# A change to a kernel

A Trainium2 kernel in raw Bass. Each change is traced through the code before it is run; then its result is given, and at the end why.

## The inputs

From the reference program:

~~~python
kernel_name = 'mk_adaln_d1_jaxref_r4_e1a56e'
~~~

The reference program's inputs, by name, type and shape:

~~~text
L0_attn_x: float32 [4, 2048, 256]
L0_attn_w_qkv: float32 [256, 768]
L0_attn_w_proj: float32 [256, 256]
L0_attn_b_proj: float32 [256]
L0_ffn_gate_w: float32 [8, 256]
L0_ffn_w_gate: float32 [8, 256, 352]
L0_ffn_w_up: float32 [8, 256, 352]
L0_ffn_w_down: float32 [8, 352, 256]
L0_ffn_sw_gate: float32 [256, 704]
L0_ffn_sw_up: float32 [256, 704]
L0_ffn_sw_down: float32 [704, 256]
L0_c: float32 [4, 256]
L0_wmod: float32 [256, 1536]
~~~

## The kernel

This version passes the check below. Parts that the changes do not touch are left out, as marked.

~~~python
from collections import namedtuple
from contextlib import ExitStack
import numpy as np
import concourse.bass as bass
from concourse import mybir
F32 = mybir.dt.float32
BF16 = mybir.dt.bfloat16
F32R = mybir.dt.float32r
U32 = mybir.dt.uint32
ALU = mybir.AluOpType
ACT = mybir.ActivationFunctionType
AX = mybir.AxisListType
ds = bass.ds
P = 128
B, S, D = 4, 2048, 256
DC = D // P
H, HD = 16, 16
HALF = HD // 2
ST = 512
TPS = ST // P
SPB = S // ST
# ... lines 22 to 28 left out
MAIN = 3
HEAD_ROWS = ((0, 16, 32, 48, 64, 80), (64, 80, 96, 16, 32, 48))
SHIFT_ROW = (96, 112)
MAX_BASE = (0, 64)
# ... lines 33 to 44 left out
TOPK = 2
NST = B * SPB
# ... lines 47 to 56 left out
def block_kernel(nc, x, w_qkv, w_proj, b_proj, gate_w, w_gate, w_up, w_down, sw_gate, sw_up, sw_down,
# ... lines 58 to 77 left out
    with ExitStack() as whole:
        def keep(name, shape, dt):
            return whole.enter_context(nc.sbuf_tensor(name, shape, dt))
        C = dict(
            ident=keep("ident", [P, P], F32), ident_b=keep("ident_b", [P, P], BF16),
            mod_t=keep("mod_t", [P, len(MOD_CHUNKS), B], F32),
            ga=keep("ga", [P, B, D], F32), gb=keep("gb", [P, 2 * B, D], F32),
# ... lines 85 to 100 left out
def stand_alone(eng, held):
    eng.sem_inc(held, 1)
def setup_stage(nc, C, ident_dram, cond, wmod, gate_w):
    with ExitStack() as ctx:
        def sb(name, shape, dt=F32):
            return ctx.enter_context(nc.sbuf_tensor(name, shape, dt))
        def sem(name):
            return ctx.enter_context(nc.semaphore(name))
# ... lines 109 to 144 left out
        def _(v):
            v.wait_ge(exp_done, 1)
            v.tensor_scalar(c_den[:, :], c_exp[:, :], 1.0, None, ALU.add).then_inc(dve, 1)
# ... lines 148 to 150 left out
            v.tensor_tensor(c_silu[:, :], c_row[:, :], c_inv[:, :], ALU.mult).then_inc(dve, 1)
# ... lines 152 to 156 left out
            v.tensor_copy(c_rep[:, :, :], c_t[:, :, :].rearrange("p c b -> p (c b)").unsqueeze(2)
                          .to_broadcast([P, DC * B, P])).then_inc(c_t_done, 1)
# ... lines 159 to 164 left out
            v.tensor_scalar(sign[:, :, :, :], ps_g[:, :, :, :], 0.0, 2.0, ALU.is_ge, ALU.mult).then_inc(dve, 1)
            v.tensor_scalar(minus[:, :, :, :], ps_g[:, :, :, :], -1.0, None, ALU.mult).then_inc(dve, 1)
# ... lines 167 to 172 left out
                v.scalar_tensor_tensor(C["ga"][:, b, :], sign[:, b, 0, :], -1.0, mag[:, b, 0, :], ALU.add, ALU.mult)
# ... lines 174 to 177 left out
            v.tensor_copy(C["sb"][:, :, :], ps_g[:, :, 0, :])
# ... lines 179 to 203 left out
def qkv_stage(nc, C, x_flat, w_qkv, cos_dram, sin_dram, qk_dram, v_dram):
# ... lines 205 to 222 left out
    with ExitStack() as ctx:
        def sb(name, shape, dt=F32):
            return ctx.enter_context(nc.sbuf_tensor(name, shape, dt))
        def ps(name, shape, dt=F32):
            return ctx.enter_context(nc.psum_tensor(name, shape, dt))
        def sem(name):
            return ctx.enter_context(nc.semaphore(name))
# ... lines 230 to 233 left out
        x_in = sb("x_in", [P, SPB, TPS, D])
# ... lines 235 to 251 left out
        held = sem("p1_held")
        consts = sem("p1_consts")
        x_loaded = [sem(f"p1_x_loaded{i}") for i in range(SPB)]
# ... lines 255 to 258 left out
        pool_own = sem("p1_pool_own")
# ... lines 260 to 277 left out
        def _(sp):
# ... lines 279 to 315 left out
            for slot in range(2):
                sp.wait_ge(qk_stored[slot], 16 * QK_DMAS * (NST // 2 + 1))
                sp.wait_ge(v_stored[slot], 16 * V_DMAS * (NST // 2 + 1))
        @block.gpsimd
        def _(pool):
            pool.memset(v_out[:, :, :, :, :].rearrange("p a t h w -> p (a t h w)"), 0.0).then_inc(pool_own, 1)
            pool.wait_ge(pool_own, 1)
            pool.memset(v_out[:, :, :, :, HD:HD + 1].rearrange("p a t h w -> p (a t h) w"), 1.0).then_inc(const_init, 1)
            pool.memset(power[:, :], -0.5).then_inc(pool_own, 1)
            pool.wait_ge(pool_own, 2)
            pool.sem_inc(sum_done, TPS)
            pool.sem_inc(part3, TPS)
            def rstds(u):
                pool.wait_ge(stat_done, u + 1)
                stand_alone(pool, held)
                pool.tensor_scalar(var[:, :], mv[:, :, 1], EPS, None, ALU.add).then_inc(pool_own, 1)
                pool.wait_ge(pool_own, u + 3)
                pool.tensor_tensor(rstd[:, :], var[:, :], power[:, :], ALU.pow).then_inc(rstd_done, 1)
            def add(u, t):
# ... lines 335 to 337 left out
                pool.tensor_tensor(qk[:, t, :], rot_c[:, t, :], rot_s[:, t, :], ALU.add).then_inc(sum_done, 1)
# ... lines 339 to 353 left out
        def _(v):
            v.sem_inc(x_read, SPB)
            v.sem_inc(rope_done, TPS)
            v.sem_inc(rest_done, 2)
            def stat(u, slot, turn):
                v.wait_ge(x_loaded[slot], turn * 16)
# ... lines 360 to 375 left out
            def rope(u, t, tile):
# ... lines 377 to 384 left out
                v.tensor_tensor(s[:, :, 0:HALF], src[:, :, HALF:HD],
                                sin[:, tile, 0:HALF].unsqueeze(1).to_broadcast([P, G, HALF]), ALU.mult)
                v.tensor_tensor(s[:, :, HALF:HD], src[:, :, 0:HALF],
                                sin[:, tile, HALF:HD].unsqueeze(1).to_broadcast([P, G, HALF]), ALU.mult) \
# ... lines 389 to 395 left out
            def run(b, s, more, tile):
                for t in range(TPS):
                    if tile(t, 0):
                        rope(b * SPB + s, t, s * TPS + t)
                    if t == 0 and more:
                        stat(b * SPB + s + 1, (s + 1) % SPB, b + ((s + 1) // SPB + 1))
# ... lines 402 to 404 left out
                    if t == 1 and more:
                        normalise(b * SPB + s + 1, (s + 1) % 2, (s + 1) % SPB)
# ... lines 407 to 409 left out
        def _(act):
            act.sem_inc(ht_done, 2)
            act.sem_inc(v_done, 2)
            def modulate(u, slot, b):
                for c in range(DC):
                    act.wait_ge(ht_turned, u * DC + (c + 1))
                    stand_alone(act, held)
                    act.activation(h_t[:, slot, c, :], ps_ht[:, c, :], ACT.Identity,
                                   bias=mod_t[:, M_SA + c, ds(b, 1)], scale=mod_t[:, M_CA + c, ds(b, 1)]) \
                        .then_inc(ht_done, 1)
            def take_v(u, t, slot, turn):
                if t == 0:
                    act.wait_ge(v_stored[slot], turn * (16 * V_DMAS))
# ... lines 423 to 425 left out
            def first(u, t, slot, turn):
                if t == 0:
                    act.wait_ge(qk_stored[slot], turn * (16 * QK_DMAS))
# ... lines 429 to 435 left out
            def run(b, s, more, tile):
                for t in range(TPS):
                    if t == 2 and more:
                        modulate(b * SPB + s + 1, (s + 1) % 2, b + (s + 1) // SPB)
                    if tile(t, 0):
                        take_v(b * SPB + s, t, s % 2, b * 2 + (s // 2 + 1))
# ... lines 442 to 449 left out
        def _(pe):
# ... lines 451 to 479 left out
            def run(b, s, more, tile):
                for t in range(TPS):
                    if tile(t, 0):
                        products(b * SPB + s, t, s % 2)
# ... lines 484 to 486 left out
                    if t == 2 and more:
                        turn_h(b * SPB + s + 1, (s + 1) % 2)
            pe.wait_ge(consts, 16 * 3)
            steps_of(run, pe)
def attention_stage(nc, C, qk_dram, v_dram, o_dram):
    MROWS = 2
    NQ = SPB
# ... lines 494 to 523 left out
    def with_late():
        return UNITS[:LATE_END + 1 + LATE_LAG] + [["turn late"]] + UNITS[LATE_END + 1 + LATE_LAG:]
    def work(unit):
        return sum((what.w * what.n if isinstance(what, Piece) else P) + P for what in unit)
    def plan_of(first, maxima):
# ... lines 529 to 535 left out
        out[1].append(["turn rest"])
# ... lines 537 to 539 left out
        if not first:
            out[7].append([("turn o", -1, NQ - 1)])
        for k, u in enumerate(LAST_OF[:-1]):
            out[2 * (u + 2) + 1].append([("turn o", 0, k)])
# ... lines 544 to 566 left out
    with ExitStack() as ctx:
        def sb(name, shape, dt=F32):
            return ctx.enter_context(nc.sbuf_tensor(name, shape, dt))
        def ps(name, shape, dt=F32):
            return ctx.enter_context(nc.psum_tensor(name, shape, dt))
        def sem(name):
            return ctx.enter_context(nc.semaphore(name))
# ... lines 574 to 584 left out
        o_t = sb("o_t", [P, 2, ST])
# ... lines 586 to 590 left out
        held = sem("p2_held")
        init = sem("p2_init")
        blank = sem("p2_blank")
        pool_own = sem("p2_pool_own")
# ... lines 595 to 612 left out
        def _(sp):
            def load_region(g, slot, r):
                cols = slice(r * ST, (r + 1) * ST)
                for stack, side, which in ((k_st, 1, KPART), (q_st, 0, QPART)):
                    for odd in range(2):
                        for row, part in zip(HEAD_ROWS[odd], which):
                            src = qk_dram[ds(g, 1), side, part, :, cols].rearrange("o (a z d) t -> d z (o a) t", d=HD, z=2)
                            sp.dma_start(stack[row:row + HD, slot, odd, :, cols], src[:, odd, :, :]) \
                                .then_inc(qk_in[slot][r], 16)
            def load_v(g, slot):
                for r in range(NQ):
                    sp.dma_start(vs[:, slot, r * TPS:(r + 1) * TPS, :],
                                 v_dram[ds(g * S + r * ST, ST), :].rearrange("(n p) w -> p n w", p=P)) \
# ... lines 626 to 634 left out
            def store_o(g, k):
                sp.wait_ge(o_done, g * NQ + (k + 1 + 2))
                row = g * S + (NQ - 1 - k) * ST
                sp.dma_start(o_dram[ds(row, ST), :].rearrange("(t p) d -> p t d", p=P),
# ... lines 639 to 657 left out
            for slot in range(2):
                if slot == 1:
                    sp.wait_ge(pool_own, 3)
# ... lines 661 to 677 left out
        def _(pool):
            pool.memset(k_st[96:P, 1, :, :, :].rearrange("p z a t -> p (z a t)"), 1.0).then_inc(pool_own, 1)
            for n, stack in enumerate((k_st, q_st)):
                pool.memset(stack[0:HD, 1, 1, :, :].rearrange("p a t -> p (a t)"), 0.0).then_inc(pool_own, 1)
            pool.wait_ge(pool_own, 3)
            pool.memset(mask_qk[:, :, :], 0.0).then_inc(pool_own, 1)
            pool.memset(piece_rest[:, :, :, :].rearrange("p h n k -> p (h n k)"), LOWEST).then_inc(init, 1)
            pool.memset(piece_late[:, :, :, :].rearrange("p h n k -> p (h n k)"), LOWEST).then_inc(init, 1)
            pool.wait_ge(pool_own, 4)
            pool.affine_select(out=mask_qk[:, :, :], in_=mask_qk[:, :, :], compare_op=ALU.is_ge, fill=NEG, base=0,
                               pattern=[[0, HG], [-1, P]], channel_multiplier=1).then_inc(init, 1)
            with pool.Fori(0, GROUPS) as g:
                for u in DIAGONAL:
                    j = POSITIONS[u][1] - TPS * POSITIONS[u][0]
                    for pair in range(2):
                        pool.wait_ge(exp_done, g * STEPS + (2 * u + pair + 1 + 2))
                        stand_alone(pool, held)
# ... lines 695 to 698 left out
        def _(act):
            act.sem_inc(exp_done, 2)
            act.sem_inc(o_copied, 1)
            def copy_o(g, k):
                act.wait_ge(pv_done, g * NPOS + (LAST_OF[k] + 1 + PSLOTS))
                act.wait_ge(o_done, g * NQ + (k + 1))
                act.activation(o_t[:, k % 2, :], ps_o[:, :], ACT.Copy).then_inc(o_copied, 1)
# ... lines 706 to 723 left out
        def _(v):
# ... lines 725 to 750 left out
            def divide(g, k, count, bank, turn):
# ... lines 752 to 755 left out
                v.wait_ge(o_stored[k % 2], turn)
                v.tensor_tensor(o_out[:, k % 2, :, :], flat[:, :, 0:HD],
                                o_inv[:, k % 2, :].unsqueeze(2).to_broadcast([P, TPS * HG, HD]), ALU.mult) \
# ... lines 759 to 761 left out
            def item(what, g, gm, count, bank, stored):
                if what == "turn rest":
                    cut(gm - 1, 1, count, bank, stored[1])
                elif what == "turn late":
                    cut(gm, 0, count, bank, stored[0])
                elif isinstance(what, Piece):
# ... lines 768 to 799 left out
        def _(pe):
# ... lines 801 to 803 left out
            def turn_max(gm, l, bank):
                pe.wait_ge(max_own, gm * 2 + (l + 1))
                stand_alone(pe, held)
                pe.transpose(ps_m[0:COUNT[l][0], bank, 0:P], nmax[l][:, :], ident[:, :]).then_inc(m_done, 1)
            def turn_o(g, k, bank):
                pe.wait_ge(o_copied, g * NQ + (k + 1 + 1))
                for t in range(TPS):
                    last = pe.transpose(ps_m[:, bank, t * P:(t + 1) * P], o_t[:, k % 2, t * P:(t + 1) * P], ident[:, :])
                last.then_inc(m_done, 1)
            def piece(what, bank, slot, turn):
                qi, col, k0, w, h, n = what
                if what in FIRST_OF:
                    pe.wait_ge(qk_in[slot][FIRST_OF[what]], turn * (16 * LOADS))
                for i in range(n):
                    z, a = (h + i) % 2, (h + i) // 2
                    rows = slice(MAX_BASE[z], MAX_BASE[z] + MAIN * HD) if n == 1 else slice(0, SHIFT_ROW[z])
                    last = pe.matmul(ps_m[:, bank, i * w:(i + 1) * w], q_st[rows, slot, z, a, qi * P:(qi + 1) * P],
                                     k_st[rows, slot, z, a, k0:k0 + w], start=(i == 0),
# ... lines 822 to 826 left out
            def item(what, g, gm, bank, slot, turn):
                if what == "turn rest":
                    turn_max(gm - 1, 1, bank)
                elif what == "turn late":
                    turn_max(gm, 0, bank)
                elif isinstance(what, Piece):
                    piece(what, bank, slot, turn)
                else:
                    turn_o(g + what[1], what[2], bank)
            def scores(g, u, slot, pair):
# ... lines 837 to 839 left out
                for hh in range(2):
                    h = 2 * pair + hh
                    rows = SHIFT_ROW[h % 2] + MROWS
                    last = pe.matmul(ps_s[:, pair, hh, j * P:ST],
                                     k_st[0:rows, slot, h % 2, h // 2, kc * P:(kc + 1) * P],
                                     q_st[0:rows, slot, h % 2, h // 2, qt * ST + j * P:(qt + 1) * ST],
# ... lines 846 to 903 left out
def middle_stage(nc, C, o_dram, x_flat, w_proj, b_proj, iota_dram, x1_dram, h2_dram,
                 rows_dram, steps_dram, plan_dram):
    FIRST, LAST = -4, NST
    RSLOTS = 4
    def steps_of(run, engine):
        def within(u):
            return lambda k: 0 <= u + k < NST
        for u in range(FIRST, SPB):
            run(u // SPB, u % SPB, within(u))
        with engine.Fori(1, B - 1) as b:
            for s in range(SPB):
                run(b, s, lambda k: True)
        for u in range((B - 1) * SPB, LAST + 1):
            run(u // SPB, u % SPB, within(u))
    with ExitStack() as ctx:
        def sb(name, shape, dt=F32):
            return ctx.enter_context(nc.sbuf_tensor(name, shape, dt))
        def ps(name, shape, dt=F32):
            return ctx.enter_context(nc.psum_tensor(name, shape, dt))
        def sem(name):
            return ctx.enter_context(nc.semaphore(name))
        ident, ga, gate_t, sb_row, cb_row = (C[k] for k in ("ident", "ga", "gate_t", "sb", "cb"))
        count, plan = C["count"], C["plan"]
        wp = sb("wp", [P, DC, D])
        bp = sb("bp", [P, D])
        bga = sb("bga", [P, B, D])
        iota = sb("iota", [P, TPS, E])
# ... lines 931 to 938 stand in the diff
        var = sb("var3", [P, TPS])
        power = sb("power3", [P, TPS])
        rstd = sb("rstd3", [P, TPS])
        xn = sb("xn3", [P, TPS, D])
        scaled = sb("scaled", [P, TPS, D])
        rows = sb("rows", [P, RSLOTS, TPS, D])
# ... lines 945 to 952 left out
        which = sb("which", [P, TPS, 8], U32)
# ... lines 954 to 957 left out
        hit = sb("hit", [P, TOPK, TPS, E])
# ... lines 959 to 962 left out
        placed = sb("placed", [P, TOPK, TPS, E])
        rank = sb("rank", [P, TOPK, TPS])
        totals = sb("totals", [P, E])
        at_f = sb("at_f", [P, TOPK, TPS])
        at = sb("at", [P, RSLOTS, TOPK * TPS], U32)
# ... lines 968 to 980 left out
        mine = sb("mine", [P, NST * TOPK * TPS, E])
        made_f = sb("made_f", [P, NST * TOPK * TPS])
        zeros = sb("zeros", [P, TPS, D])
        ps_o = ps("ps_o3", [P, DC, ST])
        ps_p = ps("ps_p", [P, TPS, D])
        ps_h = ps("ps_h", [P, DC, ST])
        ps_l = ps("ps_l", [P, TPS, E])
        ps_rank = ps("ps_rank", [P, TPS + 1, E])
        ps_r, ps_all = ps_rank[:, 0:TPS, :], ps_rank[:, TPS, :]
        held = sem("p3_held")
# ... lines 991 to 1000 stand in the diff
        stat_done = sem("p3_stat")
        pool_own = sem("p3_pool_own")
        rstd_done = sem("p3_rstd")
        turned = sem("p3_turned")
        h2_done = sem("p3_h2")
# ... lines 1006 to 1009 left out
        route = sem("p3_route")
        init = sem("p3_init")
        scale_done = sem("p3_scale")
        rows_done = sem("p3_rows")
        chosen_done = sem("p3_chosen")
        ranked = sem("p3_ranked")
# ... lines 1016 to 1022 stand in the diff
        zeroed = sem("p3_zeroed")
        step_done = sem("p3_step")
        planned = sem("p3_planned")
        padded = sem("p3_padded")
# ... lines 1027 to 1032 stand in the diff
            sp.dma_start(wp[:, :, :], w_proj.rearrange("(c p) n -> p c n", p=P)).then_inc(consts, 16)
            sp.dma_start(bp[:, :], b_proj.rearrange("(o d) -> o d", o=1).to_broadcast([P, D])).then_inc(consts, 16)
# ... lines 1035 to 1041 stand in the diff
                                 .rearrange("(t p) d -> p t d", p=P)).then_inc(in_done[slot], 16)
                sp.dma_start(x_in[:, slot, :, :], x_flat[ds(u * ST, ST), :].rearrange("(t p) d -> p t d", p=P)) \
                    .then_inc(in_done[slot], 16)
            def run(b, s, has):
                u = b * SPB + s
# ... lines 1047 to 1053 stand in the diff
                    sp.wait_ge(h2_done, u * DC + (2 * DC + 2))
                    sp.dma_start(h2_dram[ds((u + 1) * P, P), :], h2[:, (s + 1) % 2, :, :].rearrange("p c t -> p (c t)")) \
                        .then_inc(h2_stored[(s + 1) % 2], 16)
            for slot in range(2):
                sp.sem_inc(x1_stored[slot], 16)
# ... lines 1059 to 1065 left out
            for e in range(E):
                row = sp.value_load(pad_at[0:1, e:e + 1], min_val=0, max_val=E * REGION - ST)
                sp.dma_start(rows_dram[ds(row, ST), :].rearrange("(t p) d -> p t d", p=P), zeros[:, :, :]) \
                    .then_inc(padded, 16)
            sp.wait_ge(padded, 16 * E)
            for slot in range(2):
                sp.wait_ge(x1_stored[slot], 16 * (NST // 2 + 1))
                sp.wait_ge(h2_stored[slot], 16 * (NST // 2 + 1))
        @block.gpsimd
        def _(pool):
            pool.memset(zeros[:, :, :].rearrange("p t d -> p (t d)"), 0.0).then_inc(zeroed, 1)
# ... lines 1077 to 1088 stand in the diff
            pool.wait_ge(init, 3)
            pool.affine_select(out=strict[:, :], in_=strict[:, :], compare_op=ALU.is_ge, fill=0.0, base=-1,
# ... lines 1091 to 1128 stand in the diff
            act.sem_inc(h2_done, 2)
            def run(b, s, has):
                u = b * SPB + s
                if has(3):
                    act.wait_ge(ot_read, u + 4)
                    act.wait_ge(o_read, u + 4 + 2)
                    for c in range(DC):
                        act.activation(o_t[:, (s + 1) % 2, c, :], ps_o[:, c, :], ACT.Copy).then_inc(ot_done, 1)
                if has(0):
                    act.wait_ge(lmax_done, u + 1)
                    act.activation(ex[:, :, :], lg[:, :, :], ACT.Exp).then_inc(ex_done, 1)
                if has(1):
                    act.wait_ge(h2_stored[(s + 1) % 2], b * 32 + (16 * ((s + 1) // 2) + 16))
                    for c in range(DC):
                        act.wait_ge(turned, u * DC + (c + 1 + DC))
                        act.activation(h2[:, (s + 1) % 2, c, :], ps_h[:, c, :], ACT.Copy).then_inc(h2_done, 1)
# ... lines 1145 to 1162 stand in the diff
                v.wait_ge(dve_own, u + 1)
                stand_alone(v, held)
                for t in range(TPS):
                    last = v.bn_aggr(mv[:, t, :], stats[:, t, :])
                last.then_inc(stat_done, 1)
            def normalise(u, slot, rslot, b):
                v.wait_ge(rstd_done, u + 1)
                for t in range(TPS):
                    last = v.tensor_scalar(xn[:, t, :], x1[:, slot, t, :], mv[:, t, 0:1], rstd[:, t:t + 1],
                                           ALU.subtract, ALU.mult)
                last.then_inc(x1_read, 1)
                v.wait_ge(x1_read, u + 1 + 2)
# ... lines 1175 to 1181 stand in the diff
                n = [0]
                def step(ins):
                    n[0] += 1
                    ins.then_inc(locate_own, 1)
                    v.wait_ge(locate_own, u * LOCATE + n[0])
                v.wait_ge(ranked, u + 1)
                v.tensor_copy(totals[:, :], ps_all[:, :])
                step(v.tensor_tensor(place[:, :, :], ps_r, count[:, :].unsqueeze(1).to_broadcast([P, TPS, E]), ALU.add))
                for i in range(TOPK):
                    last = v.tensor_tensor(placed[:, i, :, :], hit[:, i, :, :], place[:, :, :], ALU.mult)
                step(last)
                v.tensor_tensor(count[:, :], totals[:, :], count[:, :], ALU.add)
                step(v.tensor_reduce(rank[:, :, :], placed[:, :, :, :], AX.X, ALU.add))
                v.tensor_copy(C["rank"][:, ds(u * TOPK, TOPK), :], rank[:, :, :])
                v.tensor_copy(C["which"][:, ds(u * TOPK, TOPK), :],
                              which_f[:, :, 0:TOPK].rearrange("p t i -> p i t"))
                step(v.scalar_tensor_tensor(at_f[:, :, :], which_f[:, :, 0:TOPK].rearrange("p t i -> p i t"),
                                            float(REGION), rank[:, :, :], ALU.mult, ALU.add))
                assert n[0] == LOCATE
                v.tensor_copy(at[:, rslot, :], at_f[:, :, :].rearrange("p i t -> p (i t)")).then_inc(at_done, 1)
# ... lines 1202 to 1207 left out
            def choose(u):
# ... lines 1209 to 1214 left out
                step(v.tensor_reduce(z[:, :], ex[:, :, :], AX.X, ALU.add))
                step(v.reciprocal(rz[:, :], z[:, :]))
                step(v.tensor_tensor(sc[:, :, :], ex[:, :, :], wide(rz[:, :]), ALU.mult))
                stand_alone(v, held)
# ... lines 1219 to 1221 left out
                stand_alone(v, held)
# ... lines 1223 to 1226 left out
                step(v.tensor_tensor(s2[:, :], best[:, :, 0], best[:, :, 1], ALU.add))
                step(v.tensor_scalar(s2[:, :], s2[:, :], 1e-20, None, ALU.add))
                step(v.reciprocal(r2[:, :], s2[:, :]))
                v.scalar_tensor_tensor(w2[:, :, :], best[:, :, 0:2], ROUTE_SCALE, wide(r2[:, :], 2), ALU.mult, ALU.mult)
                for i in range(TOPK):
                    last = v.tensor_tensor(hit[:, i, :, :], iota[:, :, :], wide(which_f[:, :, i]), ALU.is_equal)
                step(last)
                step(v.tensor_copy(C["weight"][:, ds(u * TPS, TPS), :], w2[:, :, :]))
                v.tensor_tensor(chosen[:, :, :], hit[:, 0, :, :], hit[:, 1, :, :], ALU.add).then_inc(chosen_done, 1)
                assert n[0] == ROUTE
# ... lines 1237 to 1243 stand in the diff
                    locate(u - 1, (s - 1) % RSLOTS)
                if has(0):
                    less_maximum(u)
                if has(1):
                    normalise(u + 1, (s + 1) % 2, (s + 1) % RSLOTS, b + (s + 1) // SPB)
# ... lines 1249 to 1254 stand in the diff
            def step(ins):
                n[0] += 1
                ins.then_inc(step_done, 1)
                v.wait_ge(step_done, n[0])
            def each(a):
                return a.unsqueeze(1).to_broadcast([P, NB, E])
            v.wait_ge(tables_in, 32)
            step(v.tensor_tensor(over[:, :, :], count[:, :].unsqueeze(2).to_broadcast([P, E, MOST]), steps[:, :, :],
                                 ALU.is_gt))
            step(v.tensor_reduce(blocks[:, :], over[:, :, :], AX.X, ALU.add))
            step(v.tensor_copy(ends[:, 0, :], blocks[:, :]))
            for k in range(3):
                by = 1 << k
                v.tensor_copy(ends[:, k + 1, 0:by], ends[:, k, 0:by])
                step(v.tensor_tensor(ends[:, k + 1, by:E], ends[:, k, by:E], ends[:, k, 0:E - by], ALU.add))
            end = ends[:, 3, :]
            step(v.tensor_tensor(start[:, :], end, blocks[:, :], ALU.subtract))
            step(v.tensor_scalar(start_row[:, :], start[:, :], float(ST), None, ALU.mult))
# ... lines 1273 to 1276 left out
            v.tensor_tensor(row_e[:, 0, :, :], row_e[:, 0, :, :], inside[:, :, :], ALU.mult)
            step(v.tensor_tensor(row_e[:, 1, :, :], tables[:, 2, :, :], inside[:, :, :], ALU.mult))
            step(v.tensor_reduce(plan_f[:, :, :], row_e[:, :, :, :], AX.X, ALU.add))
            v.tensor_tensor(pad_f[:, :], tables[:, 1, 0, :], count[:, :], ALU.add)
            step(v.tensor_copy(plan[:, :, :], plan_f[:, :, :]))
            v.tensor_copy(pad_at[:, :], pad_f[:, :]).then_inc(planned, 1)
            every = [P, NST * TOPK * TPS, E]
            flat = "p a t -> p (a t)"
            step(v.tensor_tensor(mine[:, :, :], C["which"][:, :, :].rearrange(flat).unsqueeze(2).to_broadcast(every),
                                 tables[:, 2, 0, :].unsqueeze(1).to_broadcast(every), ALU.is_equal))
            step(v.tensor_tensor(mine[:, :, :], mine[:, :, :], start_row[:, :].unsqueeze(1).to_broadcast(every),
                                 ALU.mult))
            step(v.tensor_reduce(made_f[:, :], mine[:, :, :], AX.X, ALU.add))
            step(v.tensor_tensor(made_f[:, :], made_f[:, :], C["rank"][:, :, :].rearrange(flat), ALU.add))
            v.tensor_copy(C["made_at"][:, :, :].rearrange(flat), made_f[:, :])
        @block.tensor
# ... lines 1293 to 1299 stand in the diff
                    for t in range(TPS):
# ... lines 1301 to 1311 stand in the diff
                pe.wait_ge(h2_done, u * DC + DC)
                for c in range(DC):
                    for t in range(TPS):
                        last = pe.transpose(ps_h[:, c, t * P:(t + 1) * P], rows[:, rslot, t, c * P:(c + 1) * P], ident[:, :])
                    last.then_inc(turned, 1)
# ... lines 1317 to 1328 left out
                        last = pe.matmul(ps_rank[:, t, :], lhs[:, :], chosen[:, tile, :], start=(i == 0),
                                         stop=(i == len(terms) - 1))
                last.then_inc(ranked, 1)
            def run(b, s, has):
                u = b * SPB + s
# ... lines 1334 to 1344 stand in the diff
    full = F // P
    WDMAS = 2 * DC + 2
    with ExitStack() as ctx:
        def sb(name, shape, dt=F32):
            return ctx.enter_context(nc.sbuf_tensor(name, shape, dt))
        def ps(name, shape, dt=F32):
            return ctx.enter_context(nc.psum_tensor(name, shape, dt))
        def sem(name):
            return ctx.enter_context(nc.semaphore(name))
# ... lines 1354 to 1370 left out
        held = sem("p4_held")
        x_in = [sem(f"p4_x_in{i}") for i in range(2)]
# ... lines 1373 to 1391 left out
        def _(sp):
            for slot in range(2):
                sp.sem_inc(made_stored[slot], 16)
            def load(j, slot, reused):
                row = sp.value_load(plan[0:1, 0, ds(j, 1)], min_val=0, max_val=E * REGION - ST)
                e = sp.value_load(plan[0:1, 1, ds(j, 1)], min_val=0, max_val=E - 1)
# ... lines 1398 to 1401 left out
                for c in range(DC):
                    for w, src in ((wg, w_gate), (wu, w_up)):
                        sp.dma_start(w[:, slot, c, 0:F], src[ds(e, 1), c * P:(c + 1) * P, :]
                                     .rearrange("o p f -> (o p) f")).then_inc(w_in[slot], 16)
                sp.dma_start(wd[:, slot, 0:full, :], w_down[ds(e, 1), 0:full * P, :]
                             .rearrange("o (j p) n -> p (o j) n", p=P)).then_inc(w_in[slot], 16)
                sp.dma_start(wd[0:F - full * P, slot, full, :], w_down[ds(e, 1), full * P:F, :]
# ... lines 1409 to 1411 left out
                sp.dma_start(x_r[:, slot, :, :], rows_dram[ds(row, ST), :].rearrange("(t p) d -> p t d", p=P)) \
                    .then_inc(x_in[slot], 16)
            def body(it, slots, loads):
                for slot in slots:
# ... lines 1416 to 1419 left out
                    sp.dma_start(made_dram[ds(j * ST, ST), :].rearrange("(t p) d -> p t d", p=P), made[:, slot, :, :]) \
# ... lines 1421 to 1432 left out
        def _(pool):
# ... lines 1434 to 1440 left out
            def low_weights(j, slot):
                pool.wait_ge(w_high, j * 3 + 2)
                stand_alone(pool, held)
# ... lines 1444 to 1446 left out
                stand_alone(pool, held)
# ... lines 1448 to 1488 left out
        def _(v):
# ... lines 1490 to 1503 left out
            def hidden(j, i, half):
# ... lines 1505 to 1507 left out
                v.tensor_tensor(hid_f[:, half, :], act_g[:, half, :], ps_u[:, half, :], ALU.mult).then_inc(product, 1)
# ... lines 1509 to 1513 left out
            def take_made(j, slot, turn):
                v.wait_ge(down_done, j * NC + 2 * NC)
                v.wait_ge(made_stored[slot], turn * 16 + 16)
# ... lines 1517 to 1535 left out
        def _(pe):
            pe.sem_inc(x_turned, DC)
            pe.sem_inc(down_done, NC)
            def turn(j, slot, turn_no):
                pe.wait_ge(x_in[slot], turn_no * 16)
# ... lines 1541 to 1570 left out
            def body(it, slots, first, last):
                for slot in slots:
                    j = it * 2 + slot
                    for i in range(NC):
# ... lines 1575 to 1579 left out
                        if i == 1 and not last:
                            turn(j + 1, 1 - slot, it + (1 + slot))
            turn(0, 0, 1)
# ... lines 1583 to 1587 left out
def shared_stage(nc, C, h2_dram, x1_dram, made_dram, sw_gate, sw_up, sw_down, out_flat):
# ... lines 1589 to 1591 left out
    PICKS = TOPK * TPS
    with ExitStack() as ctx:
        def sb(name, shape, dt=F32):
            return ctx.enter_context(nc.sbuf_tensor(name, shape, dt))
        def ps(name, shape, dt=F32):
            return ctx.enter_context(nc.psum_tensor(name, shape, dt))
        def sem(name):
            return ctx.enter_context(nc.semaphore(name))
# ... lines 1600 to 1608 left out
        x1 = sb("x1_5", [P, 2, TPS, D])
# ... lines 1610 to 1619 left out
        weight_now = sb("weight_now", [P, 2 * TPS, TOPK])
# ... lines 1621 to 1624 left out
        held = sem("p5_held")
# ... lines 1626 to 1633 left out
        in_done = [sem(f"p5_in{i}") for i in range(2)]
# ... lines 1635 to 1651 left out
        def _(sp):
# ... lines 1653 to 1657 left out
            def load(u, slot):
                sp.wait_ge(h2_done, u + 1)
                sp.wait_ge(out_done, u + 1)
                sp.dma_start(h2[:, slot, :, :].rearrange("p c t -> p (c t)"), h2_dram[ds(u * P, P), :]) \
                    .then_inc(in_done[slot], 16)
                sp.dma_start(x1[:, slot, :, :], x1_dram[ds(u * ST, ST), :].rearrange("(t p) d -> p t d", p=P)) \
                    .then_inc(in_done[slot], 16)
            def body(it, last):
                for slot in range(2):
# ... lines 1667 to 1670 left out
                    sp.dma_start(out_flat[ds(u * ST, ST), :].rearrange("(t p) d -> p t d", p=P), y_out[:, :, :]) \
# ... lines 1672 to 1674 left out
            with sp.Fori(0, NST // 2 - 1) as it:
                body(it, False)
            body(NST // 2 - 1, True)
            sp.wait_ge(stored, 16 * (NST + 1))
        @block.gpsimd
        def _(pool):
# ... lines 1681 to 1686 left out
            def gather(u, slot):
                pool.wait_ge(got_used, u + 1)
                stand_alone(pool, held)
                pool.tensor_copy(at_now[:, slot, :].rearrange("p (i t) -> p i t", i=TOPK),
                                 made_at[:, ds(u * TOPK, TOPK), :]).then_inc(at_copied, 1)
                pool.wait_ge(at_copied, u + 1)
                stand_alone(pool, held)
# ... lines 1694 to 1697 left out
            def body(it, last):
                for slot in range(2):
# ... lines 1700 to 1702 left out
                    pool.wait_ge(in_done[slot], it * 32 + 32)
                    pool.wait_ge(gated_done, u + 1 + 1)
                    pool.wait_ge(stored, u * 16 + 16)
                    pool.tensor_tensor(y_out[:, :, :], gated[:, :, :], x1[:, slot, :, :], ALU.add).then_inc(out_done, 1)
            gather(0, 0)
            with pool.Fori(0, NST // 2 - 1) as it:
                body(it, False)
            body(NST // 2 - 1, True)
        @block.scalar
        def _(act):
            act.sem_inc(silu_done, 2)
            def high_rows(u, slot, turn_no):
                act.wait_ge(in_done[slot], turn_no * 32)
# ... lines 1716 to 1730 left out
            with act.Fori(0, NST // 2 - 1) as it:
                body(it, False)
            body(NST // 2 - 1, True)
        @block.vector
        def _(v):
# ... lines 1736 to 1741 left out
            def mix_experts(u, slot, it):
                v.wait_ge(gathered[slot], it * (16 * PICKS) + 16 * PICKS)
                for t in range(TPS):
                    last = v.tensor_scalar(first[:, t, :], got[:, slot, t, :], weight_now[:, slot * TPS + t, 0:1], None,
                                           ALU.mult)
# ... lines 1747 to 1749 left out
                for t in range(TPS):
                    last = v.scalar_tensor_tensor(mix[:, t, :], got[:, slot, TPS + t, :],
                                                  weight_now[:, slot * TPS + t, 1:2], first[:, t, :], ALU.mult, ALU.add)
                last.then_inc(got_used, 1)
            def hidden(u, i):
# ... lines 1755 to 1757 left out
                v.tensor_tensor(hid_f[:, i % 2, :], act_g[:, i % 2, :], ps_u[:, i % 2, :], ALU.mult).then_inc(product, 1)
# ... lines 1759 to 1768 left out
            def finish(u, slot):
# ... lines 1770 to 1772 left out
                v.tensor_tensor(total[:, :, :], ps_d[:, slot, :, :], mix[:, :, :], ALU.add).then_inc(summed, 1)
                v.wait_ge(summed, u + 3)
                v.wait_ge(out_done, u + 2)
                v.tensor_tensor(gated[:, :, :], total[:, :, :], gb_now[:, :].unsqueeze(1).to_broadcast([P, TPS, D]),
                                ALU.mult).then_inc(gated_done, 1)
            def body(it, first, last):
                for slot in range(2):
                    u = it * 2 + slot
                    for i in range(NC):
# ... lines 1782 to 1784 left out
                        if i == 0 and slot == 0:
                            v.wait_ge(gated_done, it * 2 + 1)
                            v.wait_ge(got_used, it * 2 + 2)
                            v.tensor_copy(weight_now[:, :, :], weight[:, ds(it * (2 * TPS), 2 * TPS), :])
                            v.tensor_copy(gb_now[:, :], gb[:, ds(it, 1), :].rearrange("p o d -> p (o d)")) \
# ... lines 1790 to 1800 left out
            with v.Fori(1, NST // 2 - 1) as it:
                body(it, False, False)
            body(NST // 2 - 1, False, True)
            finish(NST - 1, 1)
        @block.tensor
        def _(pe):
# ... lines 1807 to 1837 left out
            with pe.Fori(1, NST // 2) as it:
                body(it, False)
            down(NST - 1, NC - 1, 1)
_INS = ['L0_attn_x', 'L0_attn_w_qkv', 'L0_attn_w_proj', 'L0_attn_b_proj', 'L0_ffn_gate_w', 'L0_ffn_w_gate',
        'L0_ffn_w_up', 'L0_ffn_w_down', 'L0_ffn_sw_gate', 'L0_ffn_sw_up', 'L0_ffn_sw_down', 'L0_c', 'L0_wmod']
def kernel(**inputs):
# ... lines 1844 to 1853 left out
    args.append(nc.dram_tensor("out_dram", (B, S, D), _mybir.dt.float32, kind="ExternalOutput").ap())
# ... lines 1855 to 1857 left out
~~~

## The check

Each version is built for the chip and then run in the instruction-level simulator with its race detector on. The run must end, and the outputs must be finite and agree with the reference within bounds. A version can fail by a data race, a semaphore race, a deadlock, NaN or inf, wrong values, a read of memory that it has not written, or a refusal by the build. The simulator fills memory that was never written with NaN and refuses most reads of bytes that still belong to an earlier tile.

## Change 1, to the kernel above

~~~diff
--- before.py
+++ after.py
@@ -931,8 +931,8 @@
         o_in = sb("o_in", [P, 2, TPS, D])
         x_in = sb("x_in3", [P, 2, TPS, D])
         o_t = sb("o_t3", [P, 2, DC, ST])
-        y = sb("y", [P, 2, TPS, D])
-        xb = sb("xb", [P, 2, TPS, D])
+        wp_ga = sb("wp_ga", [P, DC, B, D])
+        top_row = sb("top_row", [P, P])
         x1 = sb("x1", [P, 2, TPS, D])
         stats = sb("stats3", [P, TPS, 6])
         mv = sb("mv3", [P, TPS, 2])
@@ -991,10 +991,10 @@
         consts = sem("p3_consts")
         in_done = [sem(f"p3_in{i}") for i in range(2)]
         o_read = sem("p3_o_read")
-        xb_done = sem("p3_xb")
+        folded = sem("p3_folded")
+        biased = sem("p3_biased")
         ot_done = sem("p3_ot")
         ot_read = sem("p3_ot_read")
-        y_done = sem("p3_y")
         x1_done = sem("p3_x1")
         x1_read = sem("p3_x1_read")
         dve_own = sem("p3_dve_own")
@@ -1016,7 +1016,6 @@
         locate_own = sem("p3_locate_own")
         at_done = sem("p3_at")
         scattered = sem("p3_scattered")
-        rows_out = sem("p3_rows_out")
         x1_stored = [sem(f"p3_x1_stored{i}") for i in range(2)]
         h2_stored = [sem(f"p3_h2_stored{i}") for i in range(2)]
         tables_in = sem("p3_tables")
@@ -1027,6 +1026,7 @@
         IN_DMAS = 1 + GPB
         ROUTE = 11
         LOCATE = 4
+        SCATTER = 16 * TOPK * TPS
         block = ctx.enter_context(nc.Block())
         @block.sync
         def _(sp):
@@ -1035,7 +1035,7 @@
             sp.dma_start(iota[:, :, :], iota_dram).then_inc(consts, 16)
             def load(u, slot, b, part):
                 sp.wait_ge(o_read, u + 1)
-                sp.wait_ge(xb_done, u + 1)
+                sp.wait_ge(x1_done, u + 1)
                 for hg in range(GPB):
                     sp.dma_start(o_in[:, slot, :, hg * HG * HD:(hg + 1) * HG * HD],
                                  o_dram[ds(b * (GPB * S) + (hg * S + part * ST), ST), :]
@@ -1047,7 +1047,7 @@
                 if has(4):
                     load(u + 4, s % 2, b + 1, s)
                 if has(2):
-                    sp.wait_ge(x1_done, u + 3)
+                    sp.wait_ge(x1_done, u + 3 + 2)
                     sp.dma_start(x1_dram[ds((u + 2) * ST, ST), :].rearrange("(t p) d -> p t d", p=P), x1[:, s % 2, :, :]) \
                         .then_inc(x1_stored[s % 2], 16)
                 if has(1):
@@ -1077,12 +1077,12 @@
             pool.memset(power[:, :], -0.5).then_inc(pool_own, 1)
             pool.wait_ge(pool_own, 1)
             pool.wait_ge(consts, 48)
+            pool.memset(top_row[:, :], 0.0).then_inc(pool_own, 1)
+            pool.wait_ge(pool_own, 2)
+            pool.memset(top_row[0:1, :], 1.0).then_inc(biased, 1)
             for b in range(B):
-                last = pool.tensor_tensor(bga[:, b, :], ga[:, b, :], bp[:, :], ALU.mult)
-            last.then_inc(pool_own, 1)
-            pool.wait_ge(pool_own, 2)
-            pool.sem_inc(xb_done, 2)
-            pool.sem_inc(rows_out, RSLOTS)
+                pool.tensor_tensor(bga[:, b, :], ga[:, b, :], bp[:, :], ALU.mult).then_inc(biased, 1)
+            pool.wait_ge(biased, 1 + B)
             pool.memset(count[:, :], 0.0).then_inc(init, 1)
             pool.memset(ones[:, :], 1.0).then_inc(init, 1)
             pool.memset(strict[:, :], 1.0).then_inc(init, 1)
@@ -1091,38 +1091,24 @@
                                pattern=[[1, P]], channel_multiplier=-1).then_inc(init, 1)
             def scatter(u, rslot):
                 pool.wait_ge(at_done, u + 2)
+                if not (isinstance(u, int) and u < 2):
+                    pool.wait_ge(scattered, u * SCATTER - SCATTER)
                 stand_alone(pool, held)
                 for j in range(TOPK * TPS):
                     pool.indirect_dma_start(rows_dram, bass.IndirectOffsetOnAxis(at[:, rslot, j:j + 1], 0),
                                             rows[:, rslot, j % TPS, :], None).then_inc(scattered, 16)
-                pool.wait_ge(scattered, u * (16 * TOPK * TPS) + 16 * TOPK * TPS)
-                pool.sem_inc(rows_out, 1)
             def run(b, s, has):
                 u = b * SPB + s
-                slot = s % 2
-                turn = b * 2 + (s // 2 + 2)
-                if has(2):
-                    pool.wait_ge(in_done[slot], turn * (16 * IN_DMAS))
-                    stand_alone(pool, held)
-                    pool.tensor_tensor(xb[:, slot, :, :], x_in[:, slot, :, :],
-                                       bga[:, ds(b + (s + 2) // SPB, 1), :].to_broadcast([P, TPS, D]), ALU.add) \
-                        .then_inc(xb_done, 1)
                 if has(1):
                     pool.wait_ge(stat_done, u + 2)
                     stand_alone(pool, held)
                     pool.tensor_scalar(var[:, :], mv[:, :, 1], EPS, None, ALU.add).then_inc(pool_own, 1)
                     pool.wait_ge(pool_own, u + 4)
                     pool.tensor_tensor(rstd[:, :], var[:, :], power[:, :], ALU.pow).then_inc(rstd_done, 1)
-                if has(2):
-                    pool.wait_ge(xb_done, u + 3 + 2)
-                    pool.wait_ge(y_done, u + 3 + 1)
-                    pool.wait_ge(x1_stored[slot], turn * 16)
-                    pool.wait_ge(x1_read, u + 3)
-                    pool.tensor_tensor(x1[:, slot, :, :], y[:, slot, :, :], xb[:, slot, :, :], ALU.add) \
-                        .then_inc(x1_done, 1)
                 if has(-1):
                     scatter(u - 1, (s - 1) % RSLOTS)
             steps_of(run, pool)
+            pool.wait_ge(scattered, SCATTER * NST)
         @block.scalar
         def _(act):
             act.sem_inc(ot_done, 2)
@@ -1145,18 +1131,19 @@
             steps_of(run, act)
         @block.vector
         def _(v):
-            v.sem_inc(y_done, 1)
+            v.sem_inc(x1_done, 2)
             v.sem_inc(x1_read, 2)
             v.sem_inc(at_done, 1)
             v.wait_ge(init, 4)
             def wide(a, m=E):
                 return a.unsqueeze(2).to_broadcast([P, TPS, m])
-            def gate_projection(u, slot, b):
+            def residual(u, slot, turn):
                 v.wait_ge(ot_read, u + 1 + 1)
-                v.tensor_tensor(y[:, slot, :, :], ps_p[:, :, :], ga[:, ds(b, 1), :].to_broadcast([P, TPS, D]),
-                                ALU.mult).then_inc(y_done, 1)
+                v.wait_ge(x1_stored[slot], turn * 16)
+                v.wait_ge(x1_read, u + 1)
+                v.tensor_tensor(x1[:, slot, :, :], ps_p[:, :, :], x_in[:, slot, :, :], ALU.add).then_inc(x1_done, 1)
             def statistics(u, slot):
-                v.wait_ge(x1_done, u + 1)
+                v.wait_ge(x1_done, u + 1 + 2)
                 for t in range(TPS):
                     last = v.bn_stats(stats[:, t, :], x1[:, slot, t, :])
                 last.then_inc(dve_own, 1)
@@ -1175,7 +1162,8 @@
                 v.tensor_tensor(scaled[:, :, :], xn[:, :, :], cb_row[:, ds(b, 1), :].to_broadcast([P, TPS, D]),
                                 ALU.mult).then_inc(scale_done, 1)
                 v.wait_ge(scale_done, u + 1)
-                v.wait_ge(rows_out, u + 1)
+                if not (isinstance(u, int) and u < RSLOTS):
+                    v.wait_ge(scattered, u * SCATTER - (RSLOTS - 1) * SCATTER)
                 v.tensor_tensor(rows[:, rslot, :, :], scaled[:, :, :], sb_row[:, ds(b, 1), :].to_broadcast([P, TPS, D]),
                                 ALU.add).then_inc(rows_done, 1)
             def locate(u, rslot):
@@ -1237,7 +1225,7 @@
             def run(b, s, has):
                 u = b * SPB + s
                 if has(2):
-                    gate_projection(u + 2, s % 2, b + (s + 2) // SPB)
+                    residual(u + 2, s % 2, b * 2 + (s // 2 + 2))
                 if has(1):
                     statistics(u + 1, (s + 1) % 2)
                 if has(-1):
@@ -1249,6 +1237,9 @@
                 if has(0):
                     choose(u)
             v.wait_ge(consts, 48)
+            for b in range(B):
+                v.tensor_tensor(wp_ga[:, :, b, :], wp[:, :, :], ga[:, b, :].unsqueeze(1).to_broadcast([P, DC, D]),
+                                ALU.mult).then_inc(folded, 1)
             steps_of(run, v)
             v.wait_ge(at_done, NST + 1)
             n = [0]
@@ -1293,7 +1284,7 @@
         def _(pe):
             pe.sem_inc(o_read, 2)
             pe.sem_inc(ot_read, 1)
-            def front(u, slot, turn):
+            def front(u, slot, turn, b):
                 pe.wait_ge(in_done[slot], turn * (16 * IN_DMAS))
                 pe.wait_ge(ot_done, u * DC + DC)
                 for c in range(DC):
@@ -1301,11 +1292,13 @@
                         last = pe.transpose(ps_o[:, c, t * P:(t + 1) * P], o_in[:, slot, t, c * P:(c + 1) * P], ident[:, :])
                 last.then_inc(o_read, 1)
                 pe.wait_ge(ot_done, u * DC + (DC + 2))
-                pe.wait_ge(y_done, u + 1)
+                pe.wait_ge(x1_done, u + 2)
                 for t in range(TPS):
                     for c in range(DC):
-                        last = pe.matmul(ps_p[:, t, :], o_t[:, slot, c, t * P:(t + 1) * P], wp[:, c, :],
-                                         start=(c == 0), stop=(c == DC - 1))
+                        pe.matmul(ps_p[:, t, :], o_t[:, slot, c, t * P:(t + 1) * P],
+                                  wp_ga[:, c, ds(b, 1), :].rearrange("p o d -> p (o d)"), start=(c == 0), stop=False)
+                    last = pe.matmul(ps_p[:, t, :], top_row[:, :], bga[:, ds(b, 1), :].rearrange("p o d -> p (o d)"),
+                                     start=False, stop=True)
                 last.then_inc(ot_read, 1)
             def back(u, slot, rslot):
                 pe.wait_ge(rows_done, u + 1)
@@ -1334,11 +1327,13 @@
                 if has(-1):
                     ranks(u - 1)
                 if has(3):
-                    front(u + 3, (s + 1) % 2, b * 2 + ((s + 3) // 2 + 1))
+                    front(u + 3, (s + 1) % 2, b * 2 + ((s + 3) // 2 + 1), b + (s + 3) // SPB)
                 if has(1):
                     back(u + 1, (s + 1) % 2, (s + 1) % RSLOTS)
             pe.wait_ge(consts, 48)
             pe.wait_ge(init, 4)
+            pe.wait_ge(biased, 1 + B)
+            pe.wait_ge(folded, B)
             steps_of(run, pe)
 def expert_stage(nc, C, rows_dram, made_dram, w_gate, w_up, w_down):
     NC = -(-F // P)
~~~

### Trace

1. The diff in order.
 - Buffers: `y`, `xb` go; `wp_ga` [P,DC,B,D] and `top_row` [P,P] come.
 - Semaphores: `xb_done`, `y_done`, `rows_out` go; `folded`, `biased` come; `SCATTER = 16*TOPK*TPS` = 128.
 - SP: `load` waits on `x1_done` u+1; the x1 store waits for u+3+2.
 - Pool setup: `top_row` memsets and `bga` products increment `biased`.
 - Pool scatter: the full wait after the DMAs becomes a lagged wait before them; the residual work leaves Pool; a final wait is added.
 - Vector: seeds `x1_done` with 2; `residual` reads `ps_p` and `x_in` and writes `x1`; `statistics` waits two higher; the `rows` write waits on `scattered`; `wp_ga` is filled.
 - PE: `front` takes b, multiplies by `wp_ga`, and adds a `top_row` by `bga` matmul.

2. Is the algebra the same? The old value is (o@wp)*ga + x + ga*bp. `ga[:, b, :]` multiplied token rows on every partition, so it is a replicated row, and scaling the columns of `wp` by it gives the same product. `top_row` is 1 in partition 0 and 0 elsewhere, so its matmul adds partition 0 of `bga` to all 128 token rows. The full memset increments `pool_own` to 2, Pool waits for 2, and only then row 0 becomes 1.0. The values agree up to fp32 rounding.

3. Are the new operands written before PE reads them? Pool gives `biased` 1 + 4 increments; PE waits for `1 + B` = 5. Vector gives `folded` 4; PE waits for 4. Vector and Pool both wait for `consts` 48 before reading `wp` and `bp`. Both waits stand ahead of `steps_of(run, pe)`, which closes this.

4. PSUM accumulation: for each t the matmuls are c=0 with start, c=1 without, then the bias without start and with stop. A [P,256] fp32 output is 1 KiB, so two t values share a bank. The Trainium skill's PSUM page says a later start clears the bank's bits, not its data; t=0 is complete before t=1 starts, so nothing is lost. `residual` has one PSUM input and one SBUF input and writes fp32 SBUF, which is legal for Vector.

5. `x1_done` arithmetic: the seed is 2, and after residual(w) the count is w+3. `load(u)` waits for u+1, which is residual(u-2): it frees `x_in`. PE's `front(u)` waits for u+2, which is residual(u-1): it frees `ps_p`. For u=0 the wait is 2, met by the seed; u=8 waits for 10, met by residual(7); u=15 waits for 17, met by residual(14). The store of u+2 waits for u+5, exact. `statistics(w)` waits for w+3, exact.

6. `residual(w)` does not wait on `in_done`. It waits for `ot_read` w+2, incremented by PE after `front(w)`, which waited for all of `in_done[slot]` including the x load. It also waits for `x1_read` w+1: seed 2 plus normalise(w-2). `x1_stored` at `turn*16` keeps the turn the removed Pool code used. At w=2 that is 32: the seed of 16 and the store of x1 0. Closed.

7. Can the engines stop? Vector's residual(u+2) needs front(u+2), which PE issues in run(u-1) and which needs residual(u+1), also first in Vector's run(u-1). SP's load(u+4) needs residual(u+2), whose store dependence lies in SP's run(u-2). The cycle advances. Pool's `pool_own` begins at 2; rstd for w waits for w+3, and its own add makes 2+w+1. It matches.

8. Are `rows` and `at` protected in the intended count? normalise(w) writes slot w%4, last scattered by w-4. It waits for (w-3)*128, the nominal total of scatters 0 to w-4. w=4 waits for 128, w=8 for 640, w=15 for 1536. PE's old transposes of w-4 precede the rank work of w-2 that Vector already met in `locate`. locate(w-1) comes after normalise(w), so it has the same nominal protection for `at`.

9. Do those counts identify the DMAs? All scatters increment the one semaphore `scattered`. The old code waited for (u+1)*128 after each group, so the next group was never issued with one outstanding. Now groups 0 and 1 are issued without any wait. scatter(2) executes `wait_ge(scattered, 128)` with groups 0 and 1 both possibly outstanding, 256 increments in all. Does 128 mean group 0 finished?

10. Each indirect DMA adds 16. The Trainium skill's DMA page says these are one increment from each of 16 engines that finish independently, and warns that two DMAs in flight sharing a semaphore can fill each other's count. Group 0 could contribute 120 and group 1 eight, and 128 is met. No other wait drains group 0 first. Nor does sharing Pool's queue help: the same page says two DMAs through one queue are not ordered in completion.

11. The middle trip repeats it. scatter(8) waits for 896 = 7*128, nominally groups 0 to 6; group 7 was issued after a wait for 768 and may be outstanding with group 6. Either can meet 896. At u=15 the wait is 1792, with groups 13 and 14 open. The final wait for 2048 is a full total and is sound.

12. Vector's wait has the same fault with a consequence. normalise(4) waits for 128 before overwriting `rows` slot 0, read by group 0. locate(2) is done by then, and group 1 may be in flight, so its increments can release Vector while a group 0 DMA still reads slot 0. A data race follows from the ambiguous wait; the wait is the first cause. The other DMA streams have per-slot semaphores (`in_done[slot]`, `x1_stored[slot]`).

13. Space: 16 KiB per partition for `y` and `xb` goes (2*4*256*4 = 8 KiB each), and 8 KiB plus 512 bytes comes. The sum falls.

14. Weighing: arithmetic, residual handshakes, bias and PSUM close. What stays open is the partial-total wait on `scattered` with two groups outstanding, first reached at scatter(2). The forecast is a semaphore race, ahead of the data race on `rows` it would permit. The remaining doubt is whether the detector takes DMAs of Pool's queue as ordered.

Verdict before the run: it fails with a semaphore race (chance of passing: 29 in 100).

### Result

The version failed with a semaphore race.

~~~text
SemaphoreRace: Pool (I-14201) waits for semaphore $195 p3_scattered >= 128, which can be met by Pool (I-14141) (incremented it to 16), Pool (I-14144) (incremented it to 32), Pool (I-14147) (incremented it to 48), Pool (I-14150) (incremented it to 64), Pool (I-14153) (incremented it to 80), Pool (I-14156) (incremented it to 96), Pool (I-14159) (incremented it to 112), Pool (I-14162) (incremented it to 128) and also by Pool (I-14172) (incremented it to 144), Pool (I-14175) (incremented it to 160), Pool (I-14178) (incremented it to 176), Pool (I-14181) (incremented it to 192), Pool (I-14184) (incremented it to 208), Pool (I-14187) (incremented it to 224), Pool (I-14190) (incremented it to 240), Pool (I-14193) (incremented it to 256): on hardware the wait may pass after either.
~~~

## Trying a fix

Steps 9 and 10 found it: `p3_scattered` >= 128 in scatter(2) can be met by group 0 (I-14141 to I-14162) or with help from group 1 (I-14172 to I-14193). Waiting for all earlier groups before issuing also cures step 12's wait, with one semaphore.

~~~diff
--- before.py
+++ after.py
@@ -1092,6 +1092,6 @@
             def scatter(u, rslot):
                 pool.wait_ge(at_done, u + 2)
-                if not (isinstance(u, int) and u < 2):
-                    pool.wait_ge(scattered, u * SCATTER - SCATTER)
+                if not (isinstance(u, int) and u < 1):
+                    pool.wait_ge(scattered, u * SCATTER)
                 stand_alone(pool, held)
                 for j in range(TOPK * TPS):
~~~

Pool now waits for 128 before group 1 and 1920 before group 15, always the full total issued. Vector's wait for (w-3)*128 is sound too, since group w-3 is issued only after that same count. The wait still comes before the next group, so Pool's intervening work overlaps the scatter; only the second outstanding group goes. No buffer or semaphore is added. The risk is a later fault in the residual path that this race hid. Chance of passing: 85 in 100.

The patched version passed the check.

The run confirms that full totals at Pool's wait satisfy the check; the patched version was not run on a chip. The patch cures the ambiguous wait, but with more order than needed: it gives up two scatter groups in flight, which the change allowed. A group can still overlap Pool's `rstd` work before the next group. Separate semaphores for alternate groups could keep two groups in flight; Vector's wait would then move to the semaphore of group w-4. In the patch as run, Vector's wait needs no edit, as the forecast argues.

## Why change 1 failed

The deciding rule comes from the message and from the Trainium skill's DMA page: a DMA's 16 increments come from engines that finish independently, so a count below the total of the DMAs in flight on one semaphore does not tell which of them have finished, unless the increments left out of the count are ordered after the wait or after the increments that it counts. Before the change, the wait for `u * (16 * TOPK * TPS) + 16 * TOPK * TPS` after each group kept two groups from being outstanding together.

A chip could be harmed (not run): in the failing version, Vector's `normalise(4)` can pass its wait and overwrite `rows` slot 0 while a late group 0 DMA is still reading it.

The trace in hindsight. The forecast of the trace was right, and steps 9 and 10 decided it. Step 9 has one false phrase: groups 0 and 1 "are issued without any wait". Each still executes `pool.wait_ge(at_done, u + 2)`, for 2 and 3; what they lack is a wait on `scattered`. The finding stands. Step 1 is also loose: it says the `top_row` memsets increment `biased`, but the full memset increments `pool_own` and only the memset of row 0 increments `biased`, as steps 2 and 3 count it. The result settles the doubt in step 14: sharing Pool's queue does not order the increments for this checker. Step 12's second fault, Vector's wait, likely would be reported too (not run); the patched version does not have it, because Pool issues group w-3 only after the count that `normalise(w)` waits for.

To carry over. When a full wait after each DMA group is replaced by a lagged wait on the same semaphore, list the groups that can be outstanding at that wait; a threshold below their full total identifies the older group only if the newer group's increments are ordered after the wait or after the increments that the wait counts, as the patch arranges for Vector's wait.
